# A change to a kernel

A Trainium2 kernel in raw Bass for eight cores. Each change is traced through the code before it is run; then its result is given, and at the end why.

## The inputs

From the reference program:

~~~python
kernel_name = 'mk_macaron_d2_jaxref_r8_055f7f'
~~~

The reference program's inputs, by name, type and shape, before any split over the cores:

~~~text
L0_attn_x: float32 [4, 512, 128]
L0_attn_w_qkv: float32 [128, 384]
L0_attn_w_proj: float32 [128, 128]
L0_attn_b_proj: float32 [128]
L0_ffn_g1: float32 [128]
L0_ffn_Wq: float32 [128, 128]
L0_ffn_Wdkv: float32 [128, 64]
L0_ffn_Wuk: float32 [64, 128]
L0_ffn_Wuv: float32 [64, 128]
L0_ffn_Wo: float32 [128, 128]
L0_ffn_g2: float32 [128]
L0_ffn_gate_w: float32 [128, 8]
L0_ffn_w1: float32 [8, 128, 256]
L0_ffn_w2: float32 [8, 256, 128]
L1_attn_ln1_g: float32 [4, 128]
L1_attn_ln1_b: float32 [4, 128]
L1_attn_Wq: float32 [4, 128, 256]
L1_attn_bq: float32 [4, 256]
L1_attn_Wk: float32 [4, 128, 256]
L1_attn_bk: float32 [4, 256]
L1_attn_w_g: float32 [4, 256, 1]
L1_attn_Wp: float32 [4, 256, 256]
L1_attn_bp: float32 [4, 256]
L1_attn_Wf: float32 [4, 256, 128]
L1_attn_bf: float32 [4, 128]
L1_attn_ln2_g: float32 [4, 128]
L1_attn_ln2_b: float32 [4, 128]
L1_attn_W1: float32 [4, 128, 512]
L1_attn_b1: float32 [4, 512]
L1_attn_W2: float32 [4, 512, 128]
L1_attn_b2: float32 [4, 128]
L1_ffn_Wr: float32 [8, 128]
L1_ffn_Wqkv: float32 [8, 128, 384]
L1_ffn_Wo: float32 [8, 128, 128]
~~~

## The kernel

This version passes the check below. Parts that the changes do not touch are left out, as marked.

~~~python
from contextlib import ExitStack
import numpy as np
import concourse.bass as bass
from concourse import mybir
P = 128
BATCHES = 4
CORES = 8
B = 1
N = 512
D = 128
NT = N // P
TILES = B * NT
H = 16
HD = D // H
QUADS = H // 4
# ... lines 16 to 20 left out
DEPTH = 4
ADIM = 256
HID = 512
MEXP = 8
MK = 64
ROT = 64
# ... lines 27 to 35 left out
        self.sem, self.per = sem, per
# ... lines 37 to 40 left out
        self.eng, self.sem, self.n = eng, sem, 0
# ... lines 42 to 78 left out
def keep_clock(pe, k, bank, n):
    for _ in range(n):
        pe.matmul(bank[:, :], k.blank[:, 0:P], k.blank[:, :], start=True, stop=True)
def load_table(act, k, function):
    act.activation(k.unread[:, :], k.ident[:, 0:1], function)
def open_buffers(nc, ctx, k):
    def sb(name, shape, dt=F32):
        return ctx.enter_context(nc.sbuf_tensor(name, shape, dt))
    k.x = sb("x", [P, TILES, D])
    k.y = sb("y", [P, TILES, D])
    k.ident = sb("ident", [P, P])
# ... lines 90 to 93 left out
    k.centre = sb("centre", [P, P])
    k.w_qkv_in = sb("w_qkv_in", [P, 3 * D])
    k.w_mla = sb("w_mla", [P, 3 * D])
    k.w_mla_out = sb("w_mla_out", [P, D])
    k.att_router = sb("att_router", [P, 3 * D + MEXP])
    k.w_att, k.router_raw = k.att_router[:, 0:3 * D], k.att_router[:, 3 * D:3 * D + MEXP]
    k.w_att_out = sb("w_att_out", [P, D])
# ... lines 101 to 105 left out
    k.router_rows = sb("router_rows", [MEXP, P])
    k.w_qkv = sb("mosa_w_qkv", [P, MEXP, 3 * D])
    k.w_rot = sb("mosa_w_rot", [P, MEXP, 2, ROT])
    k.w_out = sb("mosa_w_out", [P, MEXP, D])
    k.w_vT = sb("mosa_w_vT", [P, MEXP, D])
    k.rope = sb("rope", [P, NT, P])
    k.rope_rest = sb("rope_rest", [P, NT, P])
    k.rope_parts = sb("rope_parts", [P, 3, NT, P], BF16)
    k.router = sb("router", [P, MEXP])
    k.select = sb("select", [3 * R8, MEXP // 2, P], BF16)
    k.count = sb("count", [P, MEXP, MK], BF16)
# ... lines 117 to 124 stand in the diff
    k.values_ps, k.values_sb = (ctx.enter_context(nc.semaphore(n)) for n in ("value_weights_ps", "value_weights_sb"))
    k.ident_ok, k.blank_ok, k.ones_made, k.masks_made, k.masks_ok = (ctx.enter_context(nc.semaphore(n)) for n in (
        "ident_made", "blank_made", "ones_made", "masks_set", "masks_made"))
    k.router_ps, k.router_sb, k.order_made, k.rope_made = (ctx.enter_context(nc.semaphore(n)) for n in (
        "router_ps", "router_sb", "order_made", "rope_parts_made"))
    k.att_scaled, k.att_folded = (ctx.enter_context(nc.semaphore(n)) for n in ("att_weights_scaled", "att_weights_ps"))
    k.bank = [ctx.enter_context(nc.psum_tensor(f"bank{i}", [P, 512], F32)) for i in range(8)]
class Raw:
    pass
def open_raw(nc, ctx, k):
    def sb(name, shape):
        return ctx.enter_context(nc.sbuf_tensor(f"raw_{name}", shape, F32))
# ... lines 137 to 140 left out
    w.wq = sb("wq", [P, D])
    w.g1 = sb("g1", [P, 1])
def open_attention(nc, ctx, k):
    def sb(name, shape, dt=F32):
# ... lines 145 to 151 stand in the diff
    with ExitStack() as ctx:
        take = Semaphores(nc, ctx, k)
        consts = take("consts_made")
        with Part(k) as block:
            @block.sync
            def _(sp):
                sp.dma_start(w.g1[:, :], a["L0_ffn_g1"].rearrange("(p o) -> p o", o=1)).then_inc(k.mla_in, 16)
                sp.dma_start(w.wdkv[:, :], a["L0_ffn_Wdkv"]).then_inc(k.mla_in, 16)
                sp.dma_start(w.wq[:, :], a["L0_ffn_Wq"]).then_inc(k.mla_in, 16)
                leave(sp, k)
            @block.scalar
            def _(act):
                act.dma_start(k.x[:, :, :], a["L0_attn_x"].rearrange("b (t p) d -> p (b t) d", p=P)).then_inc(k.x_in, 16)
                act.dma_start(w.wukv[:, 0:D], a["L0_ffn_Wuk"]).then_inc(k.mla_in, 16)
                act.dma_start(w.wukv[:, D:2 * D], a["L0_ffn_Wuv"]).then_inc(k.mla_in, 16)
# ... lines 167 to 170 left out
            def _(pool):
                pool.memset(k.ident[:, :], 0.0).then_inc(consts, 1)
                pool.memset(k.blank[:, :], 0.0).then_inc(k.blank_ok, 1)
                pool.wait_ge(consts, 1)
                pool.affine_select(out=k.ident[:, :], in_=k.ident[:, :], compare_op=ALU.not_equal, fill=1.0,
# ... lines 176 to 182 stand in the diff
                dve.memset(k.kT[:, :, :, :], 0.0)
                dve.wait_ge(k.ident_ok, 1)
                dve.tensor_scalar(k.centre[:, :], k.ident[:, :], 1.0 / D, None, ALU.subtract)
                leave(dve, k)
# ... lines 187 to 192 left out
def make_masks(pool, k):
    pool.wait_ge(k.ident_ok, 1)
    pool.tensor_copy(k.identb[:, :], k.ident[:, :]).then_inc(k.masks_ok, 1)
    pool.memset(k.mask_wide[:, :], 0.0).then_inc(k.masks_made, 1)
    pool.wait_ge(k.masks_made, 1)
    pool.affine_select(out=k.mask_wide[:, N - P:N], in_=k.mask_wide[:, N - P:N], compare_op=ALU.is_ge, fill=NEG,
# ... lines 199 to 204 stand in the diff
        self.scaled, self.ps, self.evac, self.done = (ctx.enter_context(nc.semaphore(n)) for n in (
# ... lines 206 to 218 stand in the diff
        sp.dma_start(k.w_out[:, :, :], a["L1_ffn_Wo"].rearrange("e d j -> d e j")).then_inc(k.mosa_in, 16)
        sp.dma_start(k.rope[:, :, :], a["rope"].rearrange("(t p) j -> p t j", p=P)).then_inc(k.mosa_in, 16)
    def dve_scale(self, dve):
        w = self.k.raw
        dve.wait_ge(self.k.mla_in, 16 * 5)
        dve.tensor_scalar(w.wdkv[:, :], w.wdkv[:, :], w.g1[:, 0:1], None, ALU.mult).then_inc(self.scaled, 1)
        dve.tensor_scalar(w.wq[:, :], w.wq[:, :], w.g1[:, 0:1], HD ** -0.5, ALU.mult, ALU.mult).then_inc(self.scaled, 1)
        dve.wait_ge(self.ps, 1)
        dve.tensor_copy(w.wdkvT[:, :], self.k.bank[6][0:64, 0:P]).then_inc(self.evac, 1)
    def dve_evacuate(self, dve):
        k = self.k
        dve.wait_ge(self.ps, 2)
        dve.tensor_copy(k.w_mla[:, 0:D], k.bank[4][:, 0:D]).then_inc(self.done, 1)
        dve.wait_ge(self.ps, 3)
        dve.tensor_copy(k.w_mla[:, D:3 * D], k.bank[3][:, 0:2 * D]).then_inc(self.done, 1)
    def pe(self, pe):
# ... lines 235 to 237 left out
        pe.matmul(k.bank[6][0:64, 0:P], w.wdkv[:, :], k.centre[:, :], start=True, stop=True).then_inc(self.ps, 1)
        pe.wait_ge(self.scaled, 2)
        pe.matmul(k.bank[4][:, 0:D], k.centre[:, :], w.wq[:, :], start=True, stop=True).then_inc(self.ps, 1)
# ... lines 241 to 244 left out
        pe.wait_ge(self.done, 2)
def attention(nc, k, name, causal, fold=None, a=None):
    with ExitStack() as ctx:
        take = Semaphores(nc, ctx, k)
        def sb(n, shape, dt=F32):
            return ctx.enter_context(nc.sbuf_tensor(f"{name}_{n}", shape, dt))
        def sem(n):
            return take(f"{name}_{n}")
        def signal(n, per):
            return Signal(sem(n), per)
        w_in, w_out = (k.w_mla, k.w_mla_out) if causal else (k.w_att, k.w_att_out)
# ... lines 256 to 263 left out
        hi = sb("hi", [P, NT, 2, D], BF16)
        q_parts, k_parts, v_ones, kT = k.q_parts, k.k_parts, k.v_ones, k.kT
        qT_max = sb("qT_max", [P, QUERY_BUFS, N], BF16)
        qT = sb("qT", [P, 2, 2, N], BF16)
        rowmax = sb("rowmax", [P, H, NT])
# ... lines 269 to 275 stand in the diff
        TQ = bank[0][:, 0:256].bitcast(BF16)
        TK = bank[0][:, 256:512].bitcast(BF16)
        S1 = [bank[1], bank[2], bank[7]]
        AV = bank[3]
        S2 = [bank[4], bank[5], bank[6]]
        X = bank[0]
        XT = [bank[7], bank[0]]
# ... lines 283 to 289 stand in the diff
            rounds += [[(j, 2, 0)] for j in range(2)]
            key_order = (0, 1, 3, 2)
        else:
            at = {kt: 512 * kt for kt in range(NT)}
            rounds = [[(j, kt, 0)] for kt in range(NT) for j in range(2)]
            key_order = tuple(range(NT))
        R = len(rounds)
        PAIRS = H // 2
        def q_from(kt):
            return P * kt if causal else 0
# ... lines 300 to 312 left out
        split = [sem(f"split_{i}") for i in range(QUADS)]
        HEAD_GROUPS = tuple(slice(4 * i, 4 * i + 4) for i in range(QUADS))
        parts_placed = [sem(f"parts_placed_{i}") for i in range(QUADS)]
        first_q, first_keys = sem("first_queries_sb"), sem("first_keys_sb")
        turned_max = signal("turned_max", PAIRS)
        k_sb = signal("k_sb", PAIRS)
        max_ps = signal("max_ps", PAIRS * 2 * NT)
        max_read = signal("max_read", PAIRS * 2 * NT)
        max_part = signal("max_part", 3 * PAIRS)
        max_rows = signal("max_rows", PAIRS)
        turned_q = signal("turned_q", PAIRS)
        q_sb = signal("q_sb", PAIRS)
# ... lines 325 to 337 stand in the diff
            max_behind, q_out = 0, 1.0
            av, last_av, av_step, av_out, turn_o = 3.5, 3.0, 1.0, 3.2, 6.8
        else:
            first_score, score, turn_ahead, out_behind, out_step, turn_q = 13.2, 13.8, 9.0, 0.4, 0.5, 11.5
# ... lines 342 to 344 left out
        for p in range(PAIRS):
            first = 8 * p
            turning = max(first - turn_ahead, -2 + 4.5 * p)
# ... lines 348 to 353 left out
            if p < len(HEAD_GROUPS) - 2:
                timed.append((first + 7.2, ("place", p + 2)))
            scores = first + (score if p else first_score)
            timed += [(scores + r * 8 / R, ("score", p, r)) for r in range(R)]
            timed += [(scores + (r + 1) * 8 / R, ("select", p, r)) for r in range(R)]
        for g in range(QUADS):
            last = 8 * (2 * g + 1) + score
            ends = [last + (r + 1) * 8 / R for kt in key_order
                    for r in range(R) if (1, kt) in [c[:2] for c in rounds[r]]]
            final = g == QUADS - 1
            if final:
# ... lines 365 to 370 stand in the diff
        steps = [("x_turned",), ("qkv",)] + steps + [("end",)]
        in_x = ("x_turned", "turn_max") if causal else ("x_turned", "turn_max", "turn_q")
        in_s2 = [s for s in steps if s[0] == "score" or causal and s[0] == "turn_q"]
        place_s2 = {s: i for i, s in enumerate(in_s2)}
        def run(eng, does):
            last = None
            for s in steps:
                if s[0] in does:
                    does[s[0]](0, *s[1:], **({"x_was": last} if s[0] in in_x and does is PE_DOES else {}))
                if s[0] in in_x:
                    last = s
        PE_DOES = {}
        def wait_x_free(eng, x_was):
            if x_was is None:
                return
            kind, at = x_was[0], x_was[1:]
            if kind == "x_turned":
                eng.wait_ge(xT_sb.sem, 2)
            elif kind == "turn_max":
                if at[0] == 0:
                    eng.wait_ge(first_q, 1)
                else:
                    eng.wait_ge(k_sb.sem, k_sb(0, at[0]))
            elif kind == "turn_q":
                eng.wait_ge(q_sb.sem, at[0] + 1)
# ... lines 396 to 414 left out
        def s2_bank(*step):
            return S2[place_s2[step] % 3]
        def wait_s2_free(eng, *step):
            i = place_s2[step] - 3
            if i < 0:
                return
            was = in_s2[i]
            if was[0] == "turn_q":
# ... lines 423 to 428 stand in the diff
            @block.sync
            def _(sp):
                enter(sp, k)
                clear_used(sp, nc, k)
                if fold:
                    fold.load(sp, a)
                leave(sp, k)
            @block.gpsimd
            def _(pool):
# ... lines 438 to 447 left out
                def max_rows_step(b, p):
                    hs = slice(2 * p, 2 * p + 2)
                    def rows(i):
                        return q_parts[:, :, hs, 48 + i].rearrange("p t h -> p h t")
                    wait_apart(max_read, max_read(b, 8 * (p + 1)))
                    pool.tensor_copy(rows(0), rowmax[:, hs, :]).then_inc(max_part.sem, 1)
                    pool.wait_ge(max_part.sem, max_part(b, 3 * p + 1))
                    pool.tensor_tensor(nm_rest[:, hs, :], rowmax[:, hs, :], rows(0), ALU.subtract).then_inc(max_part.sem, 1)
                    pool.wait_ge(max_part.sem, max_part(b, 3 * p + 2))
                    pool.tensor_copy(rows(1), nm_rest[:, hs, :]).then_inc(max_part.sem, 1)
                    pool.wait_ge(max_part.sem, max_part(b, 3 * p + 3))
                    pool.tensor_tensor(rows(2), nm_rest[:, hs, :], rows(1), ALU.subtract).then_inc(max_rows.sem, 1)
                def select_step(b, p, r):
# ... lines 461 to 464 left out
                    first, last = at[kts[0]] // P, at[kts[-1]] // P
                    own = blocks[:, first:last + 1:max(last - first, 1), :]
# ... lines 467 to 469 left out
                if fold:
                    make_masks(pool, k)
                pool.wait_ge(parts_placed[0], 1)
                place(pool, 1)
# ... lines 474 to 480 stand in the diff
                    pool.wait_ge(s_scale, 3)
                    for t in range(NT):
                        pool.tensor_scalar(k.y[:, t, :], k.x[:, t, :], mv[:, t, 0:1], scale[:, 0, t:t + 1],
# ... lines 484 to 490 stand in the diff
            @block.scalar
            def _(act):
                if not fold:
                    load_table(act, k, ACT.Exp)
                enter(act, k)
                def x_turned_step(b):
                    for i in range(2):
                        act.wait_ge(xT_ps.sem, xT_ps(b, i + 1))
                        act.copy(xT[:, N // 2 * i:N // 2 * (i + 1)], XT[i][:, 0:N // 2]).then_inc(xT_sb.sem, 1)
                def qkv_step(b):
                    for t in range(NT):
# ... lines 502 to 504 left out
                        act.mul(hi[:, t, :, :].rearrange("p s d -> p (s d)"), QK[t][:, 0:2 * D],
                                scale[:, 1, t:t + 1]).then_inc(hi_sb.sem, 1)
                    if fold:
# ... lines 508 to 514 stand in the diff
                        act.wait_ge(turned_max.sem, turned_max(b, p + 1))
                        if p >= QUERY_BUFS:
                            act.wait_ge(max_ps.sem, max_ps(b, 8 * (p - QUERY_BUFS + 1)))
                        ins = act.copy(qT_max[:, p % QUERY_BUFS, :], TQ[:, :])
# ... lines 519 to 523 left out
                    if i == 1 and p >= KEY_BUFS:
                        act.wait_ge(score_ps.sem, score_ps(b, R * (p - KEY_BUFS + 1)))
# ... lines 526 to 529 left out
                def score_step(b, p, r):
                    n, g = R * p + r, p // 2
                    act.wait_ge(score_ps.sem, score_ps(b, n + 1))
                    if r == 0 and p % 2 == 0 and g >= 2:
                        act.wait_ge(av_ps.sem, av_ps(b, g - 1))
                    j, kt = rounds[r][0][:2]
                    w = sum(N - q_from(c[1]) for c in rounds[r])
                    act.activation(probs[:, g % 2, 2 * (p % 2) + j, at[kt]:at[kt] + w], s2_bank("score", p, r)[:, 0:w],
# ... lines 538 to 555 stand in the diff
            @block.vector
            def _(dve):
                def variances(i, tiles):
                    for t in tiles:
# ... lines 560 to 562 left out
                    for t in tiles:
# ... lines 564 to 568 left out
                    dve.tensor_scalar(var[:, 1, own], mv[:, own, 1], 1.0 + 1e-6 if causal else 1.0,
                                      1e-6 * eps if causal else eps, ALU.mult, ALU.add).then_inc(s_var, 1)
                enter(dve, k)
                dve.wait_ge(k.x_in, 16)
# ... lines 573 to 594 left out
                def max_step(b, p, i, j):
# ... lines 596 to 600 left out
                    if causal:
                        if n >= 4:
                            dve.wait_ge(max_read.sem, max_read(b, n - 3))
                        dve.tensor_tensor_reduce(k.masked[:, n % 4, 0:keys(t)], S1[n % 3][:, 0:keys(t)], k.mask_wide[:, N - keys(t):N],
                                                 1.0, NEG, ALU.add, ALU.max, row).then_inc(max_read.sem, 1)
                    else:
                        dve.tensor_reduce(row, S1[n % 3][:, 0:keys(t)], AX.X, ALU.max).then_inc(max_read.sem, 1)
                def turn_q_step(b, p):
                    dve.wait_ge(turned_q.sem, turned_q(b, p + 1))
# ... lines 610 to 631 stand in the diff
                        tok = (k.y if causal else k.x)[:, 2 * i:2 * i + 2, :]
                        dve.tensor_tensor(tok, END_P[i][:, 0:N // 2].rearrange("p (t d) -> p t d", t=2), tok, ALU.add)
                run(dve, {"max": max_step, "turn_q_out": turn_q_step,
                          "o_out": o_step, "end": end})
                leave(dve, k)
            @block.tensor
            def _(pe):
                enter(pe, k)
                def x_turned_step(b, x_was):
                    pe.wait_ge(k.x_in, 16)
# ... lines 642 to 674 left out
                def max_step(b, p, i, j):
# ... lines 676 to 684 left out
                    if n >= 3:
                        pe.wait_ge(max_read.sem, max_read(b, n - 2))
# ... lines 687 to 698 left out
                def score_step(b, p, r):
# ... lines 700 to 702 left out
                    wait_s2_free(pe, "score", p, r)
                    for j, kt, col in rounds[r]:
                        w = N - q_from(kt)
                        out = s2_bank("score", p, r)
                        ins = pe.matmul(out[:, col:col + w], kT[:, p % KEY_BUFS, j, P * kt:P * kt + P],
                                        qT[:, buf, p % 2, q_from(kt):N], start=True, stop=True)
                    ins.then_inc(score_ps.sem, 1)
                def av_step(b, g, kt):
# ... lines 711 to 760 stand in the diff
                run(pe, PE_DOES)
def split_in_three(eng, done, base, parts, rest, whole):
    eng.tensor_copy(parts[0], whole).then_inc(done, 1)
    eng.wait_ge(done, base + 1)
    eng.tensor_tensor(rest, whole, parts[0], ALU.subtract).then_inc(done, 1)
    eng.wait_ge(done, base + 2)
    eng.tensor_copy(parts[1], rest).then_inc(done, 1)
    eng.wait_ge(done, base + 3)
    eng.tensor_tensor(parts[2], rest, parts[1], ALU.subtract).then_inc(done, 1)
ORDER_MADE = 11
def make_order(pool, k):
# ... lines 772 to 779 left out
    for e2 in range(2):
        own = k.select[0:R8, :, MK * e2:MK * e2 + MK]
        pool.affine_select(out=own, in_=own, compare_op=ALU.not_equal, fill=1.0, base=-e2,
                           pattern=[[-2, MEXP // 2], [0, MK]], channel_multiplier=1).then_inc(made, 1)
# ... lines 784 to 810 left out
def experts(nc, k, a, name):
    with ExitStack() as ctx:
        take = Semaphores(nc, ctx, k)
        def sb(n, shape, dt=F32):
            return ctx.enter_context(nc.sbuf_tensor(f"{name}_{n}", shape, dt))
        def sem(n):
            return take(f"{name}_{n}")
# ... lines 818 to 821 left out
        HALVES, HT, HN = 2, NT // 2, N // 2
# ... lines 823 to 843 left out
        bank = k.bank
# ... lines 845 to 853 left out
        with Part(k) as block:
# ... lines 855 to 885 left out
            def _(act):
# ... lines 887 to 892 left out
                if name == "moe1":
                    act.wait_ge(k.router_ps, 1)
                    act.copy(k.router[:, :], bank[3][:, 0:MEXP]).then_inc(k.router_sb, 1)
                for i in range(HALVES):
                    act.wait_ge(s_hps, i + 1)
                    act.mul(hT[:, HN * i:HN * i + HN], T[i][:, 0:HN], g2[:, 0:1]).then_inc(s_hsb, 1)
# ... lines 899 to 909 left out
            def _(dve):
# ... lines 911 to 933 left out
                dve.tensor_tensor(away[:, :, :], logits[:, :, 0:EXPERTS],
                                  best[:, :, 0:1].to_broadcast([P, NT, EXPERTS]), ALU.subtract).then_inc(s_away, 1)
# ... lines 936 to 1037 left out
def rope_table():
    half = ROT // 2
# ... lines 1040 to 1044 left out
def mosa(nc, k, name, make_rot, out=None, stored=None):
    with ExitStack() as ctx:
        take = Semaphores(nc, ctx, k)
        def sb(n, shape, dt=F32):
            return ctx.enter_context(nc.sbuf_tensor(f"{name}_{n}", shape, dt))
        def sem(n):
            return take(f"{name}_{n}")
        E = MEXP
        PAIRS = E // 2
        ROUNDS = MK // 8
        TAKEN = -1.0
        R = R8
        GROUP = E // 2 * MK
        HALVES, HT, HN = 2, NT // 2, N // 2
# ... lines 1059 to 1093 left out
        probs = sb("probs", [P, PAIRS, MK])
# ... lines 1095 to 1098 left out
        bank = k.bank
        HT_PS, LOGIT, GATE = (bank[0], bank[1]), bank[2], bank[6]
# ... lines 1101 to 1103 left out
        TURNS, SWAPPED, RESTS, V = bank[4], bank[5], bank[6], bank[7]
# ... lines 1105 to 1125 left out
        with Part(k) as block:
# ... lines 1127 to 1139 left out
            def _(pool):
# ... lines 1141 to 1153 left out
                pool.tensor_copy(gate_part[0:R, :], gate[:, :]).then_inc(s_parts, 1)
                pool.wait_ge(s_parts, 1)
                pool.tensor_tensor(gate_rest[:, :], gate[:, :], gate_part[0:R, :], ALU.subtract).then_inc(s_parts, 1)
# ... lines 1157 to 1159 left out
                pool.tensor_tensor(gate_part[2 * R:3 * R, :], gate_rest[:, :], gate_mid[:, :], ALU.subtract).then_inc(s_parts, 1)
# ... lines 1161 to 1214 left out
            def _(dve):
                own = Chain(dve, steps)
                enter(dve, k)
                for i in range(HALVES):
                    tiles = range(HT * i, HT * i + HT)
# ... lines 1220 to 1230 left out
                def normed(t):
                    return dve.tensor_scalar(k.y[:, t, :], k.x[:, t, :], mv[:, t, 0:1], rstd[:, t:t + 1],
                                             ALU.subtract, ALU.mult)
# ... lines 1234 to 1247 left out
                for r in range(ROUNDS):
                    src = GATE[0:R, :] if r == 0 else work[:, (r - 1) % 2, :]
# ... lines 1250 to 1278 left out
                for g in range(2):
                    first, second = (slice(ROT * g + ROT // 2 * i, ROT * g + ROT // 2 * (i + 1)) for i in range(2))
# ... lines 1281 to 1320 left out
            def _(pe):
# ... lines 1322 to 1396 left out
                for e in range(E):
                    half = slice(MK * (e % 2), MK * (e % 2) + MK)
# ... lines 1399 to 1414 left out
                for e in range(E):
                    g, own = e // (E // 2), slice(MK * (e % (E // 2)), MK * (e % (E // 2)) + MK)
                    rows, half = slice(ROT * g, ROT * g + ROT), slice(MK * (e % 2), MK * (e % 2) + MK)
                    at = MK * (e % (E // 2) // 2)
# ... lines 1419 to 1430 left out
                for i in range(PAIRS):
                    for e2 in range(2):
                        rows = slice(MK * e2, MK * e2 + MK)
# ... lines 1434 to 1441 left out
                for e in range(E):
                    i, half = e // 2, slice(MK * (e % 2), MK * (e % 2) + MK)
                    h, at = i // (PAIRS // 2), D * (i % (PAIRS // 2))
# ... lines 1445 to 1476 left out
def open_additive(nc, ctx, k):
    w = k.add = Additive()
    def sb(name, shape, dt=F32):
        return ctx.enter_context(nc.sbuf_tensor(f"add_{name}", shape, dt))
# ... lines 1481 to 1494 left out
    w.rows = sb("rows", [P, DEPTH, 2 + D])
# ... lines 1496 to 1500 left out
    w.vectors_in, w.weights_in, w.mlp_in, w.scaled, w.biases, w.bpf_made = (
        ctx.enter_context(nc.semaphore(f"add_{n}")) for n in (
            "vectors_in", "weights_in", "mlp_in", "scaled", "biases_made", "bpf_made"))
    w.vecs_ps, w.bias_ps, w.wp_ps, w.sides_ps, w.wpf_ps, w.joined_ps, w.rows_ps = (
        ctx.enter_context(nc.semaphore(f"add_{n}_ps")) for n in ("vecs", "bias", "wp", "sides", "wpf", "joined", "rows"))
    w.vecs_sb, w.bias_sb, w.wpT_sb, w.sides_sb, w.wpf_sb, w.joined_sb, w.rows_sb = (
        ctx.enter_context(nc.semaphore(f"add_{n}_sb")) for n in (
            "vecs", "bias", "wpT", "sides", "wpf", "joined", "rows"))
def load_additive(sp, k, a):
    w = k.add
    for at, name in ((V_BQ, "bq"), (V_BK, "bk"), (V_WG, "w_g"), (V_BP, "bp"), (V_G1, "ln1_g"), (V_B1, "ln1_b"),
                     (V_G2, "ln2_g"), (V_B2, "ln2_b"), (V_UP, "b1")):
        src = a["L1_attn_" + name]
        src = src.rearrange("l n o -> l (n o)") if name == "w_g" else src
        src = src.rearrange("l (c p) -> (l c) p", p=P)
# ... lines 1516 to 1602 left out
        ins = pe.matmul(Bk[:, HEAD + D:JOINED], w.k_aug[:, l % 2, c, :], w.k_aug[:, l % 2, c, :],
                        start=c == 0, stop=c == C2 - 1)
# ... lines 1605 to 1615 left out
        ins = pe.matmul(F[:, 2:2 + D], w.vecs[:, col:col + 1].to_broadcast([P, P]), w.q_side[:, l, c, QF:QF + D],
                        start=c == 0, stop=c == C2 - 1)
# ... lines 1618 to 1642 left out
def fold_act_sides(act, k, E, l):
# ... lines 1644 to 1647 left out
    for s, side in enumerate((w.q_aug, w.k_aug)):
        for c in range(C2):
            n, at = (s * DEPTH + l) * C2 + c, ADIM * s + P * c
# ... lines 1651 to 1673 left out
def additive(nc, k, name="add"):
    with ExitStack() as ctx:
        take = Semaphores(nc, ctx, k)
        def sb(n, shape, dt=F32):
            return ctx.enter_context(nc.sbuf_tensor(f"{name}_{n}", shape, dt))
        def sem(n):
            return take(f"{name}_{n}")
        def signal(n, per):
            return Signal(sem(n), per)
        HALVES, HT, HN = 2, NT // 2, N // 2
# ... lines 1684 to 1726 left out
        bank = k.bank
# ... lines 1728 to 1750 left out
        def tiles(h):
# ... lines 1752 to 1756 left out
        def tail(t, part):
            at = D * (2 * (t // 2) + part)
# ... lines 1759 to 1761 left out
        with Part(k) as block:
# ... lines 1763 to 1828 left out
            def _(act):
                load_table(act, k, ACT.Gelu)
                enter(act, k)
                for i in range(DEPTH):
                    src, ahead = (x if i == 0 else z), i + 1
# ... lines 1834 to 1885 left out
            def _(dve):
# ... lines 1887 to 1913 left out
                for i in range(DEPTH):
                    src = x if i == 0 else z
# ... lines 1916 to 2012 left out
                    def normed(h):
                        dve.wait_ge(rstd_ok.sem, rstd_ok(i, h + 1))
                        for t in tiles(h):
                            ins = dve.tensor_scalar(zn2[:, t, :], zb[:, t, :], mv[:, 1, t, 0:1], rstd[:, t:t + 1],
                                                    ALU.subtract, ALU.mult)
                        ins.then_inc(zn2_ok.sem, 1)
# ... lines 2019 to 2040 left out
            def _(pe):
# ... lines 2042 to 2046 left out
                for i in range(DEPTH):
                    src, ahead = (x if i == 0 else z), i + 1
# ... lines 2049 to 2161 left out
def macaron_kernel(nc, out, **a):
    with ExitStack() as ctx:
        k = Kernel()
        stored = ctx.enter_context(nc.semaphore("stored"))
# ... lines 2166 to 2194 left out
~~~

## The check

Each version is built for the chip and then run in the instruction-level simulator with its race detector on. The run must end, and the outputs must be finite and agree with the reference within bounds. A version can fail by a data race, a semaphore race, a deadlock, NaN or inf, wrong values, a read of memory that it has not written, or a refusal by the build. The simulator fills memory that was never written with NaN and refuses most reads of bytes that still belong to an earlier tile. The race detector takes semaphore waits and drains, with what follows from them, as order. Queue order serves between TensorE's matmuls and transposes, except in the row-tile case below; on another engine it does not order a compute instruction's write after an earlier compute instruction's read, whatever the distance. It also counts as data races, when nothing orders them, two engines on one PSUM bank and 32-partition quadrant, reads included; two matmuls from different row tiles of one tiling mode into one bank and quadrant; and two Pool instructions in which different Q7 cores both read or both write the same 16 partitions, the cores being counted from each operand's start partition. A wait on an engine's compute instruction covers its earlier compute instructions. Most reads of SBUF or PSUM bytes last written under another tensor's name are refused, padding included.

## Change 1, to the kernel above

~~~diff
--- before.py
+++ after.py
@@ -117,8 +117,8 @@
     k.slot = sb("slot", [P, 1])
     k.order_mask = sb("order_mask", [P, MK])
     k.blank = sb("blank", [P, N], BF16)
-    k.x_in, k.mla_in, k.mla_out_in, k.att_in = (ctx.enter_context(nc.semaphore(n)) for n in (
-        "x_in", "mla_weights_in", "mla_out_weights_in", "att_weights_in"))
+    k.x_in, k.mla_in, k.mla_out_in, k.att_in, k.att_out_in = (ctx.enter_context(nc.semaphore(n)) for n in (
+        "x_in", "mla_weights_in", "mla_out_weights_in", "att_weights_in", "att_out_weights_in"))
     k.experts_in = ctx.enter_context(nc.semaphore("experts_weights_in"))
     k.mosa_in = ctx.enter_context(nc.semaphore("mosa_weights_in"))
     k.rot_made = ctx.enter_context(nc.semaphore("rot_weights_made"))
@@ -145,7 +145,7 @@
         return ctx.enter_context(nc.sbuf_tensor(f"attn_{name}", shape, dt))
     k.q_parts = sb("q_parts", [P, NT, H, SLOT], BF16)
     k.k_parts = sb("k_parts", [P, NT, H, SLOT], BF16)
-    k.v_ones = sb("v_ones", [P, NT, H, 32])
+    k.v_ones = sb("v_ones", [P, NT, H, 48])
     k.kT = sb("kT", [P, KEY_BUFS, 2, N], BF16)
 def setup(nc, k, a):
     w = k.raw
@@ -176,7 +176,7 @@
                                    base=0, pattern=[[-1, P]], channel_multiplier=1).then_inc(k.ident_ok, 1)
                 pool.memset(k.v_ones[:, :, :, :], 0.0).then_inc(k.ones_made, 1)
                 pool.wait_ge(k.ones_made, 1)
-                pool.memset(k.v_ones[:, :, :, HD:HD + 1], 1.0).then_inc(k.ones_made, 1)
+                pool.memset(k.v_ones[:, :, :, 16 + HD:17 + HD], 1.0).then_inc(k.ones_made, 1)
                 leave(pool, k)
             @block.vector
             def _(dve):
@@ -199,6 +199,11 @@
                        base=0, pattern=[[-1, P]], channel_multiplier=1).then_inc(k.masks_ok, 1)
     pool.memset(k.q_parts[:, :, :, 51:SLOT], 0.0).then_inc(k.masks_ok, 1)
 MASKS_OK = 3
+def joined_rows(sp, rows, weights, done):
+    for g in range(H // 4):
+        for j in range(4):
+            to, of = 64 * (g // 2) + 16 * j + 8 * (g % 2), HD * (4 * g + j)
+            sp.dma_start(rows[to:to + HD, :], weights[of:of + HD, :]).then_inc(done, 16)
 class MlaFold:
     def __init__(self, nc, ctx, k):
         self.k = k
@@ -206,13 +211,13 @@
             "mla_scaled", "mla_fold_ps", "mla_fold_evac", "mla_folded"))
     def load(self, sp, a):
         k = self.k
-        sp.dma_start(k.w_mla_out[:, :], a["L0_ffn_Wo"]).then_inc(k.mla_out_in, 16)
+        joined_rows(sp, k.w_mla_out, a["L0_ffn_Wo"], k.mla_out_in)
         sp.dma_start(k.gate_w[:, :], a["L0_ffn_gate_w"]).then_inc(k.experts_in, 16)
         sp.dma_start(k.g2[:, :], a["L0_ffn_g2"].rearrange("(p o) -> p o", o=1)).then_inc(k.experts_in, 16)
         sp.dma_start(k.w1[:, :, :], a["L0_ffn_w1"].rearrange("e d h -> d e h")).then_inc(k.experts_in, 16)
         sp.dma_start(k.w2[:, :, :, :], a["L0_ffn_w2"].rearrange("e (c p) d -> p e c d", p=P)).then_inc(k.experts_in, 16)
         sp.dma_start(k.w_qkv_in[:, :], a["L0_attn_w_qkv"]).then_inc(k.att_in, 16)
-        sp.dma_start(k.w_att_out[:, :], a["L0_attn_w_proj"]).then_inc(k.att_in, 16)
+        joined_rows(sp, k.w_att_out, a["L0_attn_w_proj"], k.att_out_in)
         sp.dma_start(k.b_att[:, :], a["L0_attn_b_proj"].partition_broadcast(P)).then_inc(k.att_in, 16)
         sp.dma_start(k.router_rows[:, :], a["L1_ffn_Wr"]).then_inc(k.mosa_in, 16)
         sp.dma_start(k.w_qkv[:, :, :], a["L1_ffn_Wqkv"].rearrange("e d j -> d e j")).then_inc(k.mosa_in, 16)
@@ -269,7 +274,7 @@
         nm_rest = sb("nm_rest", [P, H, NT])
         probs = sb("probs", [P, 2, 4, NT * N])
         oT = sb("oT", [P, 2, N])
-        rsum = sb("rsum", [P, 2, NT, 4])
+        rsum = sb("rsum", [P, 2, NT, 8])
         o = sb("o", [P, NT, D])
         oTn = sb("oTn", [P, N])
         bank = k.bank
@@ -283,7 +288,8 @@
         QK, V = bank[1:5], bank[5]
         XQ = TQ
         FIRST_TK = bank[4][:, 0:256].bitcast(BF16)
-        END_O, END_T, END_P = (bank[4], bank[5]), (bank[6], bank[0]), (bank[1], bank[2])
+        END_T, END_P = (bank[0], bank[7]), (bank[1], bank[2])
+        FINAL, LAST_AV = QUADS - 1, bank[7]
         if causal:
             at = {0: 0, 1: 512, 3: 896, 2: 1024}
             rounds = [[(j, 0, 0)] for j in range(2)] + [[(j, 1, 0), (j, 3, 384)] for j in range(2)]
@@ -325,13 +331,16 @@
         score_ps = signal("score_ps", PAIRS * R)
         causal_sb = signal("probs_causal", PAIRS * R)
         probs_sb = signal("probs_sb", PAIRS * R)
-        av_ps = signal("av_ps", QUADS)
-        av_sb = signal("av_sb", QUADS)
-        turned_o = signal("turned_o", QUADS)
-        sum_inv = signal("sum_inv", QUADS)
-        o_sb = signal("o_sb", QUADS)
+        av_ps = signal("av_ps", QUADS - 1)
+        half_ps = [sem(f"av_half_ps_{i}") for i in range(2)]
+        half_sb = [sem(f"av_half_sb_{i}") for i in range(2)]
+        half_rest = sem("av_half_rest")
+        av_sb = signal("av_sb", 1)
+        turned_o = signal("turned_o", 3)
+        sum_inv = signal("sum_inv", 3)
+        o_sb = signal("o_sb", 3)
         oT_ps = signal("oT_ps", 1)
-        oT_sb = signal("oT_sb", 1)
+        oT_sb = [sem(f"oT_sb_{i}") for i in range(2)]
         proj_ps = signal("proj_ps", 1)
         if causal:
             first_score, score, turn_ahead, out_behind, out_step, turn_q = 12.8, 16.8, 13.8, 1.0, 0.8, 12.9
@@ -365,6 +374,7 @@
                 timed += [(e + last_av, ("av", g, kt)) for e, kt in zip(ends, key_order)]
             else:
                 timed += [(e + av + av_step * i, ("av", g, kt)) for i, (e, kt) in enumerate(zip(ends, key_order))]
+            if g == 1:
                 done = ends[-1] + 3 * av_step
                 timed += [(done + av_out, ("av_out", g)), (done + turn_o, ("o", g)), (done + turn_o + 1, ("o_out", g))]
         steps = [s for _, s in sorted(timed, key=lambda e: e[0])]
@@ -423,6 +433,8 @@
                 eng.wait_ge(q_sb.sem, q_sb(0, was[1] + 1))
             else:
                 eng.wait_ge(probs_sb.sem, probs_sb(0, R * was[1] + was[2] + 1))
+        def end_bank(i):
+            return s2_bank("score", PAIRS - 1, R - 3 + i)
         def turned_queries(p):
             return s2_bank("turn_q", p)[:, 0:256].bitcast(BF16) if causal else XQ
         with Part(k) as block:
@@ -474,7 +486,7 @@
                 run(pool, {"max_rows": max_rows_step, "place": lambda b, i: place(pool, i),
                            **({"select": select_step} if causal else {})})
                 if fold:
-                    pool.wait_ge(k.att_in, 16 * 3)
+                    pool.wait_ge(k.att_in, 16 * 2)
                     pool.tensor_scalar(k.w_qkv_in[:, 0:D], k.w_qkv_in[:, 0:D], HD ** -0.5, None, ALU.mult).then_inc(k.att_scaled, 1)
                 if causal:
                     pool.tensor_tensor(scale[:, 0, :], var[:, 0, :], half2[:, 0, :], ALU.pow).then_inc(s_scale, 1)
@@ -484,7 +496,7 @@
                                            ALU.subtract, ALU.mult).then_inc(base_made, 1)
                 else:
                     pool.wait_ge(xT_sb.sem, 2)
-                    pool.wait_ge(k.att_in, 16 * 3)
+                    pool.wait_ge(k.att_in, 16 * 2)
                     for t in range(NT):
                         pool.tensor_tensor(k.x[:, t, :], k.x[:, t, :], k.b_att[:, :], ALU.add).then_inc(base_made, 1)
                 leave(pool, k)
@@ -508,7 +520,7 @@
                         act.wait_ge(k.ones_made, 2)
                     act.wait_ge(v_ps.sem, 1)
                     for t in range(NT):
-                        act.mul(v_ones[:, t, :, 0:HD], V[:, P * t:P * t + P].rearrange("p (h e) -> p h e", e=HD),
+                        act.mul(v_ones[:, t, :, 16:16 + HD], V[:, P * t:P * t + P].rearrange("p (h e) -> p h e", e=HD),
                                 scale[:, 1, t:t + 1]).then_inc(v_sb.sem, 1)
                 def turn_max_out(b, p, i):
                     if i == 0:
@@ -538,18 +550,14 @@
                                    ACT.Exp).then_inc(probs_sb.sem, 1)
                 def av_out(b, g):
                     act.wait_ge(av_ps.sem, av_ps(b, g + 1))
-                    act.copy(oT[:, g % 2, :], AV[:, :]).then_inc(av_sb.sem, 1)
+                    act.copy(oT[:, 0, :], AV[:, :]).then_inc(av_sb.sem, 1)
                 def end(b):
-                    for i in range(2):
-                        half = slice(N // 2 * i, N // 2 * (i + 1))
-                        act.wait_ge(av_ps.sem, av_ps(b, QUADS))
-                        act.copy(oT[:, 1, half], AV[:, half]).then_inc(av_sb.sem, 1)
-                    for i in range(2):
+                    for i in range(1 if causal else 0, 2):
                         act.wait_ge(oT_ps.sem, i + 1)
-                        act.copy(oTn[:, N // 2 * i:N // 2 * (i + 1)], END_T[i][:, 0:N // 2]).then_inc(oT_sb.sem, 1)
+                        act.copy(oTn[:, N // 2 * i:N // 2 * i + N // 2], END_T[i][:, 0:N // 2]).then_inc(oT_sb[i], 1)
                     if fold:
                         act.wait_ge(k.att_folded, 1)
-                        act.copy(k.att_router[:, :], bank[7][:, 0:3 * D + MEXP])
+                        act.copy(k.att_router[:, :], end_bank(2)[:, 0:3 * D + MEXP])
                 run(act, {"x_turned": x_turned_step, "qkv": qkv_step, "turn_max_out": turn_max_out, "score": score_step,
                           "av_out": av_out, "end": end})
                 leave(act, k)
@@ -610,22 +618,35 @@
                     if p >= 4:
                         dve.wait_ge(score_ps.sem, score_ps(b, R * (p - 3)))
                     dve.tensor_copy(qT[:, (p // 2) % 2, p % 2, :], turned_queries(p)[:, :]).then_inc(q_sb.sem, 1)
-                def normed(g, i, src, tiles):
-                    Xo = src.rearrange("p (t j e) -> p t j e", t=tiles.stop - tiles.start, j=4)
-                    sums = rsum[:, g % 2, tiles, :]
+                def normed(n, two, src, tiles):
+                    Xo = src.rearrange("p (t h e) -> p t h e", t=tiles.stop - tiles.start, h=8)
+                    sums = rsum[:, two, tiles, :]
                     dve.reciprocal(sums, Xo[:, :, :, HD]).then_inc(sum_inv.sem, 1)
-                    dve.wait_ge(sum_inv.sem, sum_inv(0, g + i + 1))
-                    oo = o[:, tiles, :].rearrange("p t (g j e) -> p t g j e", g=QUADS, j=4)
-                    dve.tensor_tensor(oo[:, :, g, :, :], Xo[:, :, :, 0:HD],
-                                      sums.unsqueeze(3).to_broadcast([P, tiles.stop - tiles.start, 4, HD]),
+                    dve.wait_ge(sum_inv.sem, sum_inv(0, n + 1))
+                    oo = o[:, tiles, 64 * two:64 * two + 64].rearrange("p t (h e) -> p t h e", e=HD)
+                    dve.tensor_tensor(oo, Xo[:, :, :, 0:HD],
+                                      sums.unsqueeze(3).to_broadcast([P, tiles.stop - tiles.start, 8, HD]),
                                       ALU.mult).then_inc(o_sb.sem, 1)
                 def o_step(b, g):
-                    dve.wait_ge(turned_o.sem, turned_o(b, g + 1))
-                    normed(g, 0, AV[:, :], slice(0, NT))
+                    dve.wait_ge(turned_o.sem, 1)
+                    normed(0, 0, AV[:, :], slice(0, NT))
                 def end(b):
-                    for i in range(2):
-                        dve.wait_ge(turned_o.sem, turned_o(b, QUADS + i))
-                        normed(QUADS - 1, i, END_O[i][:, 0:N // 2], slice(2 * i, 2 * i + 2))
+                    dve.wait_ge(half_ps[0], 1)
+                    dve.tensor_copy(oT[:, 1, 0:N // 2], AV[:, 0:N // 2]).then_inc(half_sb[0], 1)
+                    dve.tensor_copy(oT[:, 1, N // 2:N], AV[:, N // 2:N]).then_inc(half_rest, 1)
+                    if causal:
+                        dve.wait_ge(turned_o.sem, 2)
+                        normed(1, 1, end_bank(0)[:, 0:N // 2], slice(0, 2))
+                        dve.wait_ge(oT_ps.sem, 1)
+                        dve.tensor_copy(oTn[:, 0:N // 2], END_T[0][:, 0:N // 2]).then_inc(oT_sb[0], 1)
+                    dve.wait_ge(half_rest, 1)
+                    dve.wait_ge(half_ps[1], 1)
+                    dve.tensor_tensor(oT[:, 1, N // 2:N], LAST_AV[:, N // 2:N], oT[:, 1, N // 2:N], ALU.add).then_inc(half_sb[1], 1)
+                    if not causal:
+                        dve.wait_ge(turned_o.sem, 2)
+                        normed(1, 1, end_bank(0)[:, 0:N // 2], slice(0, 2))
+                    dve.wait_ge(turned_o.sem, 3)
+                    normed(2, 1, end_bank(1)[:, 0:N // 2], slice(2, 4))
                     dve.wait_ge(base_made, NT)
                     for i in range(2):
                         dve.wait_ge(proj_ps.sem, i + 1)
@@ -711,50 +732,75 @@
                     done = max(r for r in range(R) if kt in [c[1] for c in rounds[r]])
                     ready = causal_sb if causal else probs_sb
                     pe.wait_ge(ready.sem, ready(b, R * (2 * g + 1) + done + 1))
-                    if kt == key_order[0] and g:
-                        pe.wait_ge(o_sb.sem, o_sb(b, g))
-                    for j in range(4):
-                        w = N - q_from(kt)
-                        ins = pe.matmul(AV[32 * j:32 * j + 32, q_from(kt):N], v_ones[:, kt, 4 * g + j, :],
-                                        probs[:, g % 2, j, at[kt]:at[kt] + w], start=kt == key_order[0],
-                                        stop=kt == key_order[-1])
-                    if kt == key_order[-1]:
-                        ins.then_inc(av_ps.sem, 1)
+                    if kt == key_order[0] and g == 2:
+                        pe.wait_ge(o_sb.sem, 1)
+                    if causal and g == FINAL and kt == key_order[-1]:
+                        half_turned(0)
+                    def product(to, lo, hi, start, stop):
+                        for j in range(4):
+                            ins = pe.matmul(to[32 * j:32 * j + 32, lo:hi],
+                                            v_ones[:, kt, 4 * g + j, 16 * (1 - g % 2):16 * (1 - g % 2) + 32],
+                                            probs[:, g % 2, j, at[kt] + lo - q_from(kt):at[kt] + hi - q_from(kt)],
+                                            start=start, stop=stop)
+                        return ins
+                    first, last = kt == key_order[0], kt == key_order[-1]
+                    if g < FINAL:
+                        ins = product(AV, q_from(kt), N, first and g % 2 == 0, last and g % 2 == 1)
+                        if last:
+                            ins.then_inc(av_ps.sem, 1)
+                        return
+                    if q_from(kt) < N // 2:
+                        whole = kt == (1 if causal else key_order[-1])
+                        ins = product(AV, q_from(kt), N // 2, False, whole)
+                        if whole:
+                            ins.then_inc(half_ps[0], 1)
+                    if first:
+                        pe.wait_ge(max_read.sem, max_read(b, 8 * PAIRS))
+                    ins = product(LAST_AV, max(q_from(kt), N // 2), N, first, last)
+                    if last:
+                        ins.then_inc(half_ps[1], 1)
+                def half_turned(i):
+                    pe.wait_ge(half_sb[i], 1)
+                    for t in range(2):
+                        u = 2 * i + t
+                        ins = pe.transpose(end_bank(i)[:, P * t:P * t + P], oT[:, 1, P * u:P * u + P], k.ident[:, :])
+                    ins.then_inc(turned_o.sem, 1)
+                def half_joined(i):
+                    pe.wait_ge(o_sb.sem, 2 + i)
+                    for t in range(2):
+                        ins = pe.transpose(END_T[i][:, P * t:P * t + P], o[:, 2 * i + t, :], k.ident[:, :])
+                    ins.then_inc(oT_ps.sem, 1)
+                def half_out(i):
+                    pe.wait_ge(oT_sb[i], 1)
+                    for t in range(2):
+                        u = 2 * i + t
+                        ins = pe.matmul(END_P[i][:, P * t:P * t + P], oTn[:, P * u:P * u + P], w_out[:, :],
+                                        start=True, stop=True)
+                    ins.then_inc(proj_ps.sem, 1)
                 def o_step(b, g):
-                    pe.wait_ge(av_sb.sem, av_sb(b, g + 1))
+                    pe.wait_ge(av_sb.sem, 1)
                     for t in range(NT):
-                        ins = pe.transpose(AV[:, P * t:P * t + P], oT[:, g % 2, P * t:P * t + P], k.ident[:, :])
+                        ins = pe.transpose(AV[:, P * t:P * t + P], oT[:, 0, P * t:P * t + P], k.ident[:, :])
                     ins.then_inc(turned_o.sem, 1)
                 def end(b):
-                    pe.wait_ge(k.mla_out_in if causal else k.att_in, 16 * (1 if causal else 3))
-                    for i in range(2):
-                        pe.wait_ge(av_sb.sem, av_sb(b, QUADS + i))
-                        for t in range(2):
-                            u = 2 * i + t
-                            ins = pe.transpose(END_O[i][:, P * t:P * t + P], oT[:, 1, P * u:P * u + P], k.ident[:, :])
-                        ins.then_inc(turned_o.sem, 1)
+                    pe.wait_ge(k.mla_out_in if causal else k.att_out_in, 16 * H)
+                    if not causal:
+                        half_turned(0)
+                    half_joined(0)
+                    half_turned(1)
                     if fold:
                         pe.wait_ge(k.att_scaled, 1)
-                        pe.matmul(bank[7][:, 0:3 * D], k.centre[:, :], k.w_qkv_in[:, :], start=True, stop=True)
+                        pe.matmul(end_bank(2)[:, 0:3 * D], k.centre[:, :], k.w_qkv_in[:, :], start=True, stop=True)
                         pe.wait_ge(k.mosa_in, 64)
-                        pe.transpose(bank[7][:, 3 * D:3 * D + MEXP], k.router_rows[:, :],
+                        pe.transpose(end_bank(2)[:, 3 * D:3 * D + MEXP], k.router_rows[:, :],
                                      k.ident[0:MEXP, 0:MEXP]).then_inc(k.att_folded, 1)
-                    else:
-                        keep_clock(pe, k, bank[7], 2)
-                    for i in range(2):
-                        pe.wait_ge(o_sb.sem, o_sb(b, QUADS + i))
-                        for t in range(2):
-                            ins = pe.transpose(END_T[i][:, P * t:P * t + P], o[:, 2 * i + t, :], k.ident[:, :])
-                        ins.then_inc(oT_ps.sem, 1)
-                    for i in range(2):
-                        pe.wait_ge(oT_sb.sem, i + 1)
-                        for t in range(2):
-                            u = 2 * i + t
-                            ins = pe.matmul(END_P[i][:, P * t:P * t + P], oTn[:, P * u:P * u + P], w_out[:, :],
-                                            start=True, stop=True)
-                        ins.then_inc(proj_ps.sem, 1)
+                    half_out(0)
+                    if not fold:
+                        keep_clock(pe, k, AV, 1)
+                    half_joined(1)
+                    half_out(1)
                     leave(pe, k)
-                    keep_clock(pe, k, bank[6], 4)
+                    keep_clock(pe, k, AV, 4)
                 PE_DOES.update({"x_turned": x_turned_step, "qkv": qkv_step, "turn_max": turn_max_step, "max": max_step,
                                 "turn_q": turn_q_step, "score": score_step, "av": av_step, "o": o_step,
                                 "end": end})
~~~

### Trace

1. Hunks in order.
   - New semaphore `att_out_in`.
   - `v_ones` widens from 32 to 48 columns. The ones column moves to 24 and V to 16:24.
   - `joined_rows` loads `w_mla_out` and `w_att_out` in 16 DMAs each.
   - `rsum` becomes [P,2,NT,8].
   - `END_O` goes, `END_T` is banks 0 and 7, and `LAST_AV` is bank 7.
   - `half_ps`, `half_sb`, `half_rest` and a list `oT_sb` appear. `av_ps`, `av_sb`, `turned_o`, `sum_inv` and `o_sb` get new counts.
   - `av_out`/`o`/`o_out` are scheduled only for g == 1, and `end_bank` is added.
   - The Pool waits on `att_in` become 32.
   - ACT, DVE and PE have new `av`, `o` and `end` bodies. `keep_clock` moves to AV (bank 3).

2. Layout of `v_ones`. The Pool memsets all 48 columns to 0, waits `ones_made` 1, then sets `16 + HD:17 + HD` = 24:25. ACT writes 16:24 after `ones_made` 2. For even g the slice is 16:48, so V lands in rows 0..7, the sum in row 8 and zeros in 9..31. For odd g it is 0:32, with zeros in 0..15, V in 16..23 and the sum in row 24. All columns are written before they are read.

3. Do head positions agree with the weight rows? A transposed column is 32j + 16(g%2) + e. `normed` splits it with h=8 and e=16, so h = 2j + g%2, and writes o column 64*two + 8h = 64(g//2) + 16j + 8(g%2). `joined_rows` computes `to` by the same expression from `of` = 8(4g+j). For g=3, j=3: to = 64+48+8 = 120, of = 120. For g=1, j=0: to = 8, of = 32. The 16 targets tile 0..127 once. The order agrees.

4. DMA counts. `joined_rows` increments 16 times by 16 = 256, and PE waits `16 * H` = 256, so only the full total meets it. `att_in` keeps `w_qkv_in` and `b_att`, 32, matching both Pool waits. The PE read of `w_att_out` is now covered by `att_out_in`. Closed.

5. Accumulation in AV. For g=0 the first key has start True over 0:512, since q_from(0)=0. Each j writes its own quadrant, so its clear stays within it. For g=1 start is always False and it adds onto set bits, and no other start touches bank 3 in between. The last matmul makes `av_ps` 2. ACT's `av_out` with g=1 waits 2, copies to `oT[:, 0]` and sets `av_sb` 1. PE transposes into AV, DVE waits `turned_o` 1 and normalises, `o_sb` becomes 1. PE's g=2 start waits for that. ACT's reuse of probs for g=2 and g=3 waits `av_ps` 1 and 2, both of which are issued.

6. Could `av` for g=2 precede `o` on PE and deadlock? Causal: g=1 ends at 40.8+8 = 48.8, done = 51.8, `o` at 58.6. The g=2 first key is at 56.8+2.67+3.5 = 62.97. `o` comes first. For the other branch the av constants are left out, but the diff changes none of the times of these two steps.

7. Final group, causal, key order 0,1,3,2.
   - kt=0: AV 0:256, then LAST_AV 256:512 with start.
   - kt=1: AV 128:256 sets `half_ps[0]`; LAST_AV 256:512 reads probs from 512+128.
   - kt=3: q_from 384, only LAST_AV 384:512, from 896.
   - kt=2: q_from 256, LAST_AV from 1024, `half_ps[1]`.

   AV's right half keeps the g=2 sums and is copied into `oT[:, 1, 256:512]`; the add with LAST_AV completes it. Columns 0:128 need only kt=0. All probs offsets fit their blocks. Non-causal `whole` is the last key, so the left half is complete there too.

8. Is bank 7 free for LAST_AV? It was `S1[2]`. PE waits `max_read(b, 8 * PAIRS)` = 64, all reads. The first final product follows the p=7 scores (72.8 and later in the causal schedule). The max placement is left out, but the scores of a pair use its row maxima, so its max steps stand earlier.

9. Does `half_turned(0)` inside `av` deadlock in the causal case? It waits `half_sb[0]`, from DVE's `end`, which waits `half_ps[0]`, issued at kt=1. DVE's earlier steps need the g=1 `o` and earlier queries, all issued before. DVE then waits `turned_o` 2, which this call supplies. No cycle.

10. `end_bank(i)` is score round R-3+i of pair 7: three consecutive S2 entries, as the last `turn_q` (56+12.9=68.9) precedes 72.8, so they are three distinct banks of 4, 5, 6. Before writing, causal PE has waited `causal_sb` 48; non-causal `half_sb[0]` follows `half_ps[0]`, which follows `probs_sb` 64. The select body that raises `causal_sb` is partly left out, but it transforms probs that ACT has written, so the exps are behind it.

11. Causal `end`.
    - DVE: `normed(1, ...)` gives `o_sb` 2; PE `half_joined(0)` writes bank 0 and gives `oT_ps` 1; DVE copies it and sets `oT_sb[0]`.
    - DVE waits `half_rest` before the in-place add, so its write-then-read of `oT` is ordered. The add has one PSUM input and one SBUF input, which the Trainium skill's PSUM page allows for VectorE. It sets `half_sb[1]`, PE turns into `end_bank(1)`, `turned_o` becomes 3, `o_sb` 3.
    - PE writes bank 7 after `o_sb` 3, behind the LAST_AV read. ACT waits `oT_ps` 2 and writes the right half of `oTn`.

    `sum_inv` runs 1, 2, 3 with matching waits.

12. Non-causal `end`. DVE does both copies and the add before waiting `turned_o` 2. PE's `half_turned(0)` needs only `half_sb[0]`. `half_joined(0)` then waits `o_sb` 2, which DVE supplies after `half_ps[1]`, already issued. `half_turned(1)`, ACT's copy, `half_out(0)` and `half_joined(1)` follow. No cycle here.

13. Bank 0 for END_T[0]: DVE's query copies precede `o_sb` 2 on DVE, and ACT's key copies feed kT, which the scores consume. `END_P` banks 1 and 2 are covered by `max_read` 64.

14. Does `keep_clock` on AV collide with DVE's AV copies? PE waited `half_sb[1]` in `half_turned(1)`, and a wait covers earlier DVE instructions. After `leave`, bank 3 is next read by another engine only behind a later PE signal such as `router_ps`, where visible. Moving off bank 6 also avoids ACT's late read of `end_bank(2)`.

15. Fold: `end_bank(2)` takes 392 of 512 columns and ACT waits `att_folded`. Its two writers are unchanged apart from the bank.

16. Missing stop flag: AV's right half is read with no stop given on its own columns for g=2 and g=3; the only stop in bank 3 there is on the left half's last product, `whole`. The flag has no hardware effect by the PSUM page, and the hardware allows synchronised reads of partial sums. Earlier, causal columns 0:256 were also outside the only stopping matmul.

17. SBUF grows by 4*16*16*4 = 4096 bytes for `v_ones` and 64 for `rsum`; the total cannot be formed from the printed lines. Six semaphore names are added per attention and one for the kernel; that total is not visible either.

18. No fault was found. The riskiest access is the final group's use of bank 7 and its later reuse as END_T[1]; it is closed by `pe.wait_ge(max_read.sem, max_read(b, 8 * PAIRS))` and `pe.wait_ge(o_sb.sem, 2 + i)`. Remaining doubt lies in space and in left-out lines. The forecast is a pass.

Verdict before the run: it passes the check (chance of passing: 83 in 100).

### Result

The version passed the check. It also gave the right result on a Trainium2 chip.

## Why change 1 passed

A near version failed with a data race:

~~~text
PsumBankConflict: PSUM bank conflict (core 0): DVE READ(bank3) and the earlier PE WRITE(bank3) both use PSUM bank 3, partitions 0-31, and nothing orders them: the earlier instruction is PE instruction #324 and engine DVE is only synchronized with PE instructions through #323.
Prior Instruction I-1313 :  PE Matmult wait:S[mla1_probs_causal]>=46 out=[dt.float32@bank3_set+384:[[512, 32], [1, 128]]] in=[dt.float32@mla1_probs_set+9088:[[16384, 128], [1, 128]], dt.float32@attn_v_ones_set+2880:[[3072, 128], [1, 32]]] start_tensor_calc=False stop_tensor_calc=False tile_size=(128, 32) tile_position=(0, 0) 
[cut]
~~~

From that version to this one (the hunks that bear on the fault; 3 others are left out):

~~~diff
--- before.py
+++ after.py
@@ -290,5 +290,5 @@
         FIRST_TK = bank[4][:, 0:256].bitcast(BF16)
         END_T, END_P = (bank[0], bank[7]), (bank[1], bank[2])
-        FINAL = QUADS - 1
+        FINAL, LAST_AV = QUADS - 1, bank[7]
         if causal:
             at = {0: 0, 1: 512, 3: 896, 2: 1024}
@@ -634,8 +634,16 @@
                     dve.wait_ge(half_ps[0], 1)
                     dve.tensor_copy(oT[:, 1, 0:N // 2], AV[:, 0:N // 2]).then_inc(half_sb[0], 1)
-                    dve.wait_ge(turned_o.sem, 2)
-                    normed(1, 1, end_bank(0)[:, 0:N // 2], slice(0, 2))
-                    dve.wait_ge(oT_ps.sem, 1)
-                    dve.tensor_copy(oTn[:, 0:N // 2], END_T[0][:, 0:N // 2]).then_inc(oT_sb[0], 1)
+                    dve.tensor_copy(oT[:, 1, N // 2:N], AV[:, N // 2:N]).then_inc(half_rest, 1)
+                    if causal:
+                        dve.wait_ge(turned_o.sem, 2)
+                        normed(1, 1, end_bank(0)[:, 0:N // 2], slice(0, 2))
+                        dve.wait_ge(oT_ps.sem, 1)
+                        dve.tensor_copy(oTn[:, 0:N // 2], END_T[0][:, 0:N // 2]).then_inc(oT_sb[0], 1)
+                    dve.wait_ge(half_rest, 1)
+                    dve.wait_ge(half_ps[1], 1)
+                    dve.tensor_tensor(oT[:, 1, N // 2:N], LAST_AV[:, N // 2:N], oT[:, 1, N // 2:N], ALU.add).then_inc(half_sb[1], 1)
+                    if not causal:
+                        dve.wait_ge(turned_o.sem, 2)
+                        normed(1, 1, end_bank(0)[:, 0:N // 2], slice(0, 2))
                     dve.wait_ge(turned_o.sem, 3)
                     normed(2, 1, end_bank(1)[:, 0:N // 2], slice(2, 4))
@@ -729,26 +737,27 @@
                     if causal and g == FINAL and kt == key_order[-1]:
                         half_turned(0)
-                    def product(lo, hi):
+                    def product(to, lo, hi, start, stop):
                         for j in range(4):
-                            ins = pe.matmul(AV[32 * j:32 * j + 32, lo:hi],
+                            ins = pe.matmul(to[32 * j:32 * j + 32, lo:hi],
                                             v_ones[:, kt, 4 * g + j, 16 * (1 - g % 2):16 * (1 - g % 2) + 32],
                                             probs[:, g % 2, j, at[kt] + lo - q_from(kt):at[kt] + hi - q_from(kt)],
-                                            start=g % 2 == 0 and kt == key_order[0], stop=g % 2 == 1 and kt == key_order[-1])
+                                            start=start, stop=stop)
                         return ins
+                    first, last = kt == key_order[0], kt == key_order[-1]
                     if g < FINAL:
-                        ins = product(q_from(kt), N)
-                        if kt == key_order[-1]:
+                        ins = product(AV, q_from(kt), N, first and g % 2 == 0, last and g % 2 == 1)
+                        if last:
                             ins.then_inc(av_ps.sem, 1)
-                    elif causal:
-                        ins = product(q_from(kt), N)
-                        if kt == 1:
+                        return
+                    if q_from(kt) < N // 2:
+                        whole = kt == (1 if causal else key_order[-1])
+                        ins = product(AV, q_from(kt), N // 2, False, whole)
+                        if whole:
                             ins.then_inc(half_ps[0], 1)
-                        elif kt == key_order[-1]:
-                            ins.then_inc(half_ps[1], 1)
-                    elif kt < key_order[-1]:
-                        product(0, N)
-                    else:
-                        for i in range(2):
-                            product(N // 2 * i, N // 2 * i + N // 2).then_inc(half_ps[i], 1)
+                    if first:
+                        pe.wait_ge(max_read.sem, max_read(b, 8 * PAIRS))
+                    ins = product(LAST_AV, max(q_from(kt), N // 2), N, first, last)
+                    if last:
+                        ins.then_inc(half_ps[1], 1)
                 def half_turned(i):
                     pe.wait_ge(half_sb[i], 1)
~~~

The easiest place to break is the final causal group. DVE empties bank 3 while PE still has products of that group to issue.

At kt=1 the AV product over columns 128:256 raises `half_ps[0]`. Every later product goes through `product(LAST_AV, max(q_from(kt), N // 2), N, first, last)`, and `LAST_AV` is `bank[7]`. So kt=1's right half, kt=3 and kt=2 never touch bank 3. DVE copies both AV halves behind `half_ps[0]`, then adds bank 7 behind `half_ps[1]`. PE next writes AV in `keep_clock`, after `half_turned(1)` has waited for `half_sb[1]`.

The near version sent everything to AV. Its message names I-1313, PE #324: it waits `mla1_probs_causal` >= 46 (R=6, so 42+3+1) and writes bank 3 from column 384, 128 wide, which is kt=3. DVE was ordered only through #323. The DVE instruction is likely the copy of `AV[:, 0:N // 2]` behind `half_ps[0]`. The columns are disjoint, but the bank and partitions 0-31 are the same. The message and the Trainium skill's PSUM page give one rule: two engines on one bank and quadrant must be ordered, whatever the columns. Bank 7 itself is guarded by `pe.wait_ge(max_read.sem, max_read(b, 8 * PAIRS))`, which waits for 64.

The trace in hindsight. The forecast was right. Step 7 traced the deciding split between AV and LAST_AV, but never asked whether DVE's bank-3 read meets a later PE write; step 18 ranked bank 7 as riskiest instead.

Step 17 is false: "64 for `rsum`"; 2\*4\*(8-4)\*4 = 128 bytes. Step 14 is false: bank 6 and "ACT's late read of `end_bank(2)`"; with 48 scores and 8 query turns the last index is 55, 55 % 3 = 1, bank 5. Bank 6 is `end_bank(0)`, which DVE reads.

Step 8 is false in one point: the first final product does not follow all the p=7 scores. In the causal schedule it stands at 72.8+2.67+3.0 = 78.47, and score round 5 stands at 79.47. Its conclusion holds, because the wait for `max_read` 64 guards bank 7.

Steps 6, 8, 10, 13 and 14 leaned partly on left-out lines. The pass settles the doubts about SBUF space and semaphore count.

To carry over. When one engine starts reading part of a PSUM bank before an accumulation ends, list every matmul issued after the signal and check that none writes that bank and quadrant, even in other columns, until the read is waited for.
